# Reordered layer-3 tensor-engine schedule, with the second pair's projection split, mixes moved earlier and clock-keeping matmuls redistributed

A Trainium2 kernel in raw Bass, reviewed for correctness before it was run.

## The reference

~~~python
import numpy as np
import jax
import jax.numpy as jnp
def _softmax(x, axis=-1):
    return jax.nn.softmax(x, axis=axis)
def _gelu(x):
    return jax.nn.gelu(x, approximate=True)
def _silu(x):
    return jax.nn.silu(x)
def _sigmoid(x):
    return jax.nn.sigmoid(x)
def _layernorm(x, axis=-1, eps=1e-05):
    m = jnp.mean(x, axis=axis, keepdims=True)
    v = jnp.var(x, axis=axis, keepdims=True)
    return (x - m) / jnp.sqrt(v + eps)
def _scatter_add(tgt, idx, src, axis=0):
    return tgt.at[idx].add(src)
def _segment_sum(src, seg, n):
    return jax.ops.segment_sum(src, seg, n)
kernel_name = 'mk_conv_seq_d4_conv_nchw256_r4_36d872'
def setup_inputs(seed: int=0):
    np.random.seed(seed)
    _w = jnp.asarray
    def _rec_inputs():
        import jax
        import jax.numpy as jnp
        _gk = jax.random.key(seed)
        x = -0.0002928 + 1 * jax.random.normal(jax.random.fold_in(_gk, 1), (4, 64, 16, 16), jnp.float32)
        return x
    x = _rec_inputs()
    def _L0_conv_setup():
        import jax, jax.numpy as jnp
        import numpy as np
        B, C, HID, H, W = (4, 64, 32, 16, 16)
        key = jax.random.key(seed)
        ks = jax.random.split(key, 7)
        x = jax.random.normal(ks[0], (B, C, H, W), dtype=jnp.float32)
        Wq = jax.random.normal(ks[1], (HID, C), dtype=jnp.float32) * 0.02
        bq = jax.random.normal(ks[2], (HID,), dtype=jnp.float32) * 0.02
        Wk = jax.random.normal(ks[3], (HID, C), dtype=jnp.float32) * 0.02
        bk = jax.random.normal(ks[4], (HID,), dtype=jnp.float32) * 0.02
        Wv = jax.random.normal(ks[5], (C, C), dtype=jnp.float32) * 0.02
        bv = jax.random.normal(ks[6], (C,), dtype=jnp.float32) * 0.02
        return {'x': x, 'Wq': Wq, 'bq': bq, 'Wk': Wk, 'bk': bk, 'Wv': Wv, 'bv': bv}
    _L0_conv_all = _L0_conv_setup()
    _L0_conv_in = {k: v for k, v in _L0_conv_all.items() if k in ('Wq', 'bq', 'Wk', 'bk', 'Wv', 'bv')}
    del _L0_conv_all
    def _L1_conv_setup():
        import jax, jax.numpy as jnp
        import numpy as np
        key = jax.random.key(seed)
        ks = jax.random.split(key, 8)
        B, C, W, H = (4, 64, 16, 16)
        Ck = C // 8
        x = jax.random.normal(ks[0], (B, C, W, H), dtype=jnp.float32)
        sf = (6.0 / (C + Ck)) ** 0.5
        sh = (6.0 / (C + C)) ** 0.5
        Wf = jax.random.uniform(ks[1], (Ck, C), jnp.float32, -sf, sf)
        Wg = jax.random.uniform(ks[2], (Ck, C), jnp.float32, -sf, sf)
        Wh = jax.random.uniform(ks[3], (C, C), jnp.float32, -sh, sh)
        bf = jnp.zeros((Ck,), jnp.float32)
        bg = jnp.zeros((Ck,), jnp.float32)
        bh = jnp.zeros((C,), jnp.float32)
        gamma = jax.random.uniform(ks[4], (1,), jnp.float32) * 0.5
        return {'x': x, 'Wf': Wf, 'bf': bf, 'Wg': Wg, 'bg': bg, 'Wh': Wh, 'bh': bh, 'gamma': gamma}
    _L1_conv_all = _L1_conv_setup()
    _L1_conv_in = {k: v for k, v in _L1_conv_all.items() if k in ('Wf', 'bf', 'Wg', 'bg', 'Wh', 'bh', 'gamma')}
    del _L1_conv_all
    def _L2_conv_setup():
        import jax, jax.numpy as jnp
        import numpy as np
        key = jax.random.key(seed)
        kx, kq, kk, kv = jax.random.split(key, 4)
        B, C, H, W = (4, 64, 16, 16)
        scale = 1.0 / np.sqrt(C)
        return {'x': jax.random.normal(kx, (B, C, H, W), dtype=jnp.float32), 'Wq': jax.random.normal(kq, (C, C), dtype=jnp.float32) * scale, 'Wk': jax.random.normal(kk, (C, C), dtype=jnp.float32) * scale, 'Wv': jax.random.normal(kv, (C, C), dtype=jnp.float32) * scale, 'gamma': jnp.ones((1,), dtype=jnp.float32) * 0.1}
    _L2_conv_all = _L2_conv_setup()
    _L2_conv_in = {k: v for k, v in _L2_conv_all.items() if k in ('Wq', 'Wk', 'Wv', 'gamma')}
    del _L2_conv_all
    def _L3_conv_setup():
        import jax, jax.numpy as jnp
        import numpy as np
        CHANNELS = 64
        HEADS = 8
        GROUPS = 32
        EPS = 1e-05
        key = jax.random.key(seed)
        ks = jax.random.split(key, 9)
        c = CHANNELS
        s = 1.0 / np.sqrt(c)
        return {'x': jax.random.normal(ks[0], (2, c, 16, 16), dtype=jnp.float32), 'gn_w': jnp.ones((c,), jnp.float32), 'gn_b': jnp.zeros((c,), jnp.float32), 'qkv_w': jax.random.normal(ks[1], (3 * c, c), jnp.float32) * s, 'qkv_b': jnp.zeros((3 * c,), jnp.float32), 'proj_w': jax.random.normal(ks[2], (c, c), jnp.float32) * s, 'proj_b': jnp.zeros((c,), jnp.float32), 'gproj_w': jax.random.normal(ks[3], (c, c), jnp.float32) * s, 'gproj_b': jnp.zeros((c,), jnp.float32)}
    _L3_conv_all = _L3_conv_setup()
    _L3_conv_in = {k: v for k, v in _L3_conv_all.items() if k in ('gn_w', 'gn_b', 'qkv_w', 'qkv_b', 'proj_w', 'proj_b', 'gproj_w', 'gproj_b')}
    del _L3_conv_all
    return {'x': x, 'L0_conv_Wq': _L0_conv_in['Wq'], 'L0_conv_bq': _L0_conv_in['bq'], 'L0_conv_Wk': _L0_conv_in['Wk'], 'L0_conv_bk': _L0_conv_in['bk'], 'L0_conv_Wv': _L0_conv_in['Wv'], 'L0_conv_bv': _L0_conv_in['bv'], 'L1_conv_Wf': _L1_conv_in['Wf'], 'L1_conv_bf': _L1_conv_in['bf'], 'L1_conv_Wg': _L1_conv_in['Wg'], 'L1_conv_bg': _L1_conv_in['bg'], 'L1_conv_Wh': _L1_conv_in['Wh'], 'L1_conv_bh': _L1_conv_in['bh'], 'L1_conv_gamma': _L1_conv_in['gamma'], 'L2_conv_Wq': _L2_conv_in['Wq'], 'L2_conv_Wk': _L2_conv_in['Wk'], 'L2_conv_Wv': _L2_conv_in['Wv'], 'L2_conv_gamma': _L2_conv_in['gamma'], 'L3_conv_gn_w': _L3_conv_in['gn_w'], 'L3_conv_gn_b': _L3_conv_in['gn_b'], 'L3_conv_qkv_w': _L3_conv_in['qkv_w'], 'L3_conv_qkv_b': _L3_conv_in['qkv_b'], 'L3_conv_proj_w': _L3_conv_in['proj_w'], 'L3_conv_proj_b': _L3_conv_in['proj_b'], 'L3_conv_gproj_w': _L3_conv_in['gproj_w'], 'L3_conv_gproj_b': _L3_conv_in['gproj_b']}
def reference(x, L0_conv_Wq, L0_conv_bq, L0_conv_Wk, L0_conv_bk, L0_conv_Wv, L0_conv_bv, L1_conv_Wf, L1_conv_bf, L1_conv_Wg, L1_conv_bg, L1_conv_Wh, L1_conv_bh, L1_conv_gamma, L2_conv_Wq, L2_conv_Wk, L2_conv_Wv, L2_conv_gamma, L3_conv_gn_w, L3_conv_gn_b, L3_conv_qkv_w, L3_conv_qkv_b, L3_conv_proj_w, L3_conv_proj_b, L3_conv_gproj_w, L3_conv_gproj_b):
    import jax
    import jax.numpy as jnp
    def _L0_conv_ref(x, Wq, bq, Wk, bk, Wv, bv):
        import jax, jax.numpy as jnp
        import numpy as np
        B, C, HID, H, W = (4, 64, 32, 16, 16)
        b, c, h, w = x.shape
        n = h * w
        xf = x.reshape(b, c, n)
        q = jnp.einsum('bcn,oc->bon', xf, Wq) + bq[None, :, None]
        k = jnp.einsum('bcn,oc->bon', xf, Wk) + bk[None, :, None]
        v = jnp.einsum('bcn,oc->bon', xf, Wv) + bv[None, :, None]
        energy = jnp.einsum('bhi,bhj->bij', q, k)
        weight = jax.nn.softmax(energy, axis=-1)
        attn = jnp.einsum('bcj,bij->bci', v, weight)
        return x + attn.reshape(b, c, h, w)
    def _L1_conv_ref(x, Wf, bf, Wg, bg, Wh, bh, gamma):
        import jax, jax.numpy as jnp
        import numpy as np
        B, C, W, H = x.shape
        N = W * H
        xf = x.reshape(B, C, N)
        f = jnp.einsum('kc,bcn->bkn', Wf, xf) + bf[None, :, None]
        g = jnp.einsum('kc,bcn->bkn', Wg, xf) + bg[None, :, None]
        h = jnp.einsum('oc,bcn->bon', Wh, xf) + bh[None, :, None]
        attn = jax.nn.softmax(jnp.einsum('bki,bkj->bij', f, g), axis=-1)
        sa = jnp.einsum('bcj,bji->bci', h, attn).reshape(B, C, W, H)
        return gamma[0] * sa + x
    def _L2_conv_ref(x, Wq, Wk, Wv, gamma):
        import jax, jax.numpy as jnp
        import numpy as np
        B, C, H, W = x.shape
        N = H * W
        xt = x.reshape(B, C, N)
        q = jnp.einsum('oc,bcn->bon', Wq, xt)
        k = jnp.einsum('oc,bcn->bon', Wk, xt)
        v = jnp.einsum('oc,bcn->bon', Wv, xt)
        energy = jnp.einsum('bon,bom->bnm', q, k)
        attn = jax.nn.softmax(energy, axis=-1)
        out = jnp.einsum('bcm,bnm->bcn', v, attn).reshape(B, C, H, W)
        return gamma * out + x
    def _L3_conv_ref(x, gn_w, gn_b, qkv_w, qkv_b, proj_w, proj_b, gproj_w, gproj_b):
        import jax, jax.numpy as jnp
        import numpy as np
        CHANNELS = 64
        HEADS = 8
        GROUPS = 32
        EPS = 1e-05
        b, c, h, w = x.shape
        n = h * w
        hd = c // HEADS
        scale = hd ** (-0.5)
        xg = x.reshape(b, GROUPS, -1)
        mu = jnp.mean(xg, axis=-1, keepdims=True)
        var = jnp.mean((xg - mu) ** 2, axis=-1, keepdims=True)
        xn = ((xg - mu) * jax.lax.rsqrt(var + EPS)).reshape(b, c, h, w)
        xn = xn * gn_w[None, :, None, None] + gn_b[None, :, None, None]
        gfeat = jnp.mean(xn, axis=(2, 3))
        gfeat = gfeat @ gproj_w.T + gproj_b
        qkv = jnp.einsum('bchw,oc->bohw', xn, qkv_w) + qkv_b[None, :, None, None]
        q, k, v = (qkv[:, :c], qkv[:, c:2 * c], qkv[:, 2 * c:])
        q = q.reshape(b, HEADS, hd, n).transpose(0, 1, 3, 2)
        k = k.reshape(b, HEADS, hd, n) + gfeat.reshape(b, HEADS, hd, 1) * 0.1
        v = v.reshape(b, HEADS, hd, n).transpose(0, 1, 3, 2)
        attn = jax.nn.softmax(jnp.einsum('bhnd,bhdm->bhnm', q, k) * scale, axis=-1)
        out = jnp.einsum('bhnm,bhmd->bhnd', attn, v)
        out = out.transpose(0, 1, 3, 2).reshape(b, c, h, w)
        out = jnp.einsum('bchw,oc->bohw', out, proj_w) + proj_b[None, :, None, None]
        out = out + gfeat[:, :, None, None] * 0.1
        return out + x
    def _gn(v, G=32, eps=1e-05):
        B_, C_, H_, W_ = v.shape
        g = v.reshape(B_, G, C_ // G, H_, W_)
        m = jnp.mean(g, axis=(2, 3, 4), keepdims=True)
        s = jnp.var(g, axis=(2, 3, 4), keepdims=True)
        return ((g - m) / jnp.sqrt(s + eps)).reshape(v.shape)
    def _ln_c(v, eps=1e-06):
        m = jnp.mean(v, axis=1, keepdims=True)
        s = jnp.var(v, axis=1, keepdims=True)
        return (v - m) / jnp.sqrt(s + eps)
    def _ln_t(v, eps=1e-05):
        m = jnp.mean(v, axis=-1, keepdims=True)
        s = jnp.var(v, axis=-1, keepdims=True)
        return (v - m) / jnp.sqrt(s + eps)
    def _to_tokens(v):
        B_, C_, H_, W_ = v.shape
        return v.reshape(B_, C_, H_ * W_).transpose(0, 2, 1)
    def _from_tokens(t, like):
        B_, C_, H_, W_ = like.shape
        return t.transpose(0, 2, 1).reshape(B_, C_, H_, W_)
    x = _L0_conv_ref(x, L0_conv_Wq, L0_conv_bq, L0_conv_Wk, L0_conv_bk, L0_conv_Wv, L0_conv_bv)
    x = _L1_conv_ref(x, L1_conv_Wf, L1_conv_bf, L1_conv_Wg, L1_conv_bg, L1_conv_Wh, L1_conv_bh, L1_conv_gamma)
    x = _L2_conv_ref(x, L2_conv_Wq, L2_conv_Wk, L2_conv_Wv, L2_conv_gamma)
    x = _L3_conv_ref(x, L3_conv_gn_w, L3_conv_gn_b, L3_conv_qkv_w, L3_conv_qkv_b, L3_conv_proj_w, L3_conv_proj_b, L3_conv_gproj_w, L3_conv_gproj_b)
    return x
_drawn_inputs = setup_inputs
def setup_inputs(seed=0):
    import zlib
    import numpy as np
    out = dict(_drawn_inputs(seed))
    spreads = {'L1_conv_bf': (0.0, 0.614),
     'L1_conv_bg': (0.0, 0.8),
     'L1_conv_bh': (0.0, 0.367),
     'L3_conv_gn_w': (1.0, 0.2),
     'L3_conv_gn_b': (0.0, 0.1),
     'L3_conv_qkv_b': (0.0, 0.1),
     'L3_conv_proj_b': (0.0, 0.1),
     'L3_conv_gproj_b': (0.0, 0.8)}
    factors = {'L0_conv_Wq': 8.0,
     'L0_conv_bq': 8.0,
     'L0_conv_Wk': 8.0,
     'L0_conv_bk': 8.0,
     'L0_conv_Wv': 3.95,
     'L3_conv_gproj_w': 5.68}
    for name, (base, spread) in spreads.items():
        noise = np.random.default_rng([zlib.crc32(name.encode()), seed]).standard_normal(out[name].shape)
        drawn = base * np.exp(spread * noise) if base else spread * noise
        out[name] = jnp.asarray(drawn.astype(out[name].dtype))
    for name, factor in factors.items():
        out[name] = (out[name] * factor).astype(out[name].dtype)
    return out
~~~

## The kernel before

This version passed the check below.

Parts that the change does not touch are left out, as marked.

~~~python
from contextlib import ExitStack
import numpy as np
import concourse.bass as bass
from concourse import mybir
B, C, N = 4, 64, 256
PAIRS = 2
P = 128
HALF = N // 2
HID0 = 32
HID1 = 8
HEADS, HD = 8, 8
GROUP = 2
KINDS3 = 3
Q_LOW = (2, 3)
K_LOW = (1, 3)
QUAD = 32
MAXROW = KINDS3 * HD
HPG = P // QUAD
EPS = 1e-5
VALUES0 = 4
GROUPS = [
    [("w0", P), ("cols", 16)],
# ... lines 23 to 27 left out
COLS = ["b0", "b1", "bv0", "gamma1", "gamma2", "bq3", "bk3", "ones_rows",
# ... lines 29 to 38 left out
def conv_attention_chain(nc: bass.Bass, x: bass.AP, pack: bass.AP, out: bass.AP):
    f32, f32r = mybir.dt.float32, mybir.dt.float32r
    ALU, ACT, AX = mybir.AluOpType, mybir.ActivationFunctionType, mybir.AxisListType
# ... lines 42 to 44 left out
    R = range(PAIRS)
    UNITS = 4 * PAIRS
    with ExitStack() as ctx:
        def sb(name, shape, dt=f32):
            return ctx.enter_context(nc.sbuf_tensor(name, shape, dt))
        def pair_sb(name, shape, dt=f32):
            return [sb(f"{name}{p}", shape, dt) for p in R]
        def pair_sem(name):
            return [ctx.enter_context(nc.semaphore(f"{name}{p}")) for p in R]
        W = sb("W", [P, width])
# ... lines 55 to 65 left out
        X = pair_sb("X", [P, N])
# ... lines 67 to 69 left out
        V = pair_sb("V", [P, 2, P])
        VS = pair_sb("VS", [P, 2, P])
        NM = [[sb(f"NM{p}{b}", [P, 2]) for b in range(2)] for p in R]
        SUM = pair_sb("SUM", [P, 2, 2])
        RS = pair_sb("RS", [P, 2, 2])
        RB = pair_sb("RB", [P, N])
        ATT = pair_sb("ATT", [P, N])
        E = [[sb(f"E{p}{b}", [P, 2, N]) for b in range(2)] for p in R]
        ET = [[sb(f"ET{p}{b}", [P, 2, N]) for b in range(2)] for p in R]
        ST6 = pair_sb("ST6", [P, 6])
        MV = pair_sb("MV", [P, 2])
        GM = pair_sb("GM", [P, 9])
        half_pow = sb("half_pow", [P, 1])
        XN = pair_sb("XN", [P, N])
        QH, QL = pair_sb("QH", [P, N], f32r), pair_sb("QL", [P, N], f32r)
        KH, KL = pair_sb("KH", [P, N], f32r), pair_sb("KL", [P, N], f32r)
        sel = {k: sb(f"sel_{k}", [P, 2, HEADS, QUAD], f32r) for k in ("qh", "ql", "kh", "kl")}
        QKS = [sb(f"QKS{i}", [P, 2, N], f32r) for i in range(4)]
        QSA = [sb(f"QSA{i}", [P, N], f32r) for i in range(2)]
        NM3 = [sb(f"NM3{i}", [P, 2, HPG]) for i in range(2)]
        AUGW = [sb(f"AUGW{i}", [P, 2, P], f32r) for i in range(2)]
        E3 = [sb(f"E3{i}", [P, HPG, 2, N]) for i in range(3)]
        VA = pair_sb("VA", [P, 2, 2, HEADS, QUAD])
        OS = [sb(f"OS{i}", [P, 2, N]) for i in range(2)]
        R3 = [sb(f"R3{i}", [P, 4, HPG]) for i in range(2)]
        ON = pair_sb("ON", [P, 2, 2, C])
        OT = pair_sb("OT", [P, N])
        Y = pair_sb("Y", [P, N])
        PS = [ctx.enter_context(nc.psum_tensor(f"PS{p}", [P, 2048], f32)) for p in R]
# ... lines 99 to 113 left out
        w_loaded = [ctx.enter_context(nc.semaphore(f"w_loaded{g}")) for g in range(len(GROUPS))]
        prep_vector = ctx.enter_context(nc.semaphore("prep_vector"))
        ones_set = ctx.enter_context(nc.semaphore("ones_set"))
        idle_set = ctx.enter_context(nc.semaphore("idle_set"))
        prep_pool = ctx.enter_context(nc.semaphore("prep_pool"))
        q_made, k_made, v_made = pair_sem("q_made"), pair_sem("k_made"), pair_sem("v_made")
        q_out, k_out, v_out = pair_sem("q_out"), pair_sem("k_out"), pair_sem("v_out")
        a2_made = ctx.enter_context(nc.semaphore("a2_made"))
        a2_out = ctx.enter_context(nc.semaphore("a2_out"))
# ... lines 123 to 137 left out
        stacked, stack_out, scores3, maxima3, max_high, max_parts = (
            ctx.enter_context(nc.semaphore(n)) for n in
            ("stacked", "stack_out", "scores3", "maxima3", "max_high", "max_parts"))
        aug_made, aug_out, scores_t, exps3, mixed3 = (
            ctx.enter_context(nc.semaphore(n)) for n in
            ("aug_made", "aug_out", "scores_t", "exps3", "mixed3"))
        o_out, o_out_v, turned3, recips3, on_out = (
            ctx.enter_context(nc.semaphore(n))
            for n in ("o_out", "o_out_v", "turned3", "recips3", "on_out"))
        second_norm = ctx.enter_context(nc.semaphore("second_norm"))
        out_bias_made = ctx.enter_context(nc.semaphore("out_bias_made"))
        back_made, ot_out, proj_made = (
            ctx.enter_context(nc.semaphore(n)) for n in ("back_made", "ot_out", "proj_made"))
# ... lines 151 to 176 left out
        ZEROED = 2 * PAIRS + len(sel) + 1
        PREPARED = ZEROED + PAIRS + 1 + 2 * KINDS3
        @block.gpsimd
        def _(pool):
# ... lines 181 to 194 left out
            for side, low in (("q", Q_LOW), ("k", K_LOW)):
                for kind in range(KINDS3):
                    part = side + ("l" if kind in low else "h")
                    pool.tensor_copy(sel[part][:, :, :, kind * HD:(kind + 1) * HD], fold)\
                        .then_inc(prep_pool, 1)
# ... lines 200 to 203 left out
            def parts_of_maxima(u):
                rows, maxima_u = rows_of_maxima(u), NM3[u % 2][:, :, :]
                pool.wait_ge(maxima3, 2 * u + 2)
                if u >= 2:
                    pool.wait_ge(aug_made, u - 1)
                pool.tensor_copy(rows[:, :, :, MAXROW], maxima_u).then_inc(max_high, 1)
                pool.wait_ge(max_high, u + 1)
                pool.tensor_tensor(rows[:, :, :, MAXROW + 1], maxima_u,
                                   rows[:, :, :, MAXROW].bitcast(f32), ALU.subtract)\
                    .then_inc(max_parts, 1)
            def second_factors():
# ... lines 215 to 221 left out
            def second_normalised():
                m = GM[1]
                pool.wait_ge(second_norm, 2)
                pool.tensor_scalar(m[:, 6:7], MV[1][:, 0:1], m[:, 4:5], m[:, 5:6], ALU.mult,
                                   ALU.subtract).then_inc(second_norm, 1)
                pool.tensor_scalar(XN[1][:, :], X[1][:, :], m[:, 4:5], m[:, 5:6], ALU.mult,
                                   ALU.subtract).then_inc(xn_out[1], 1)
            group_rstd(0)
            group_rstd(1)
            second_factors()
            parts_of_maxima(0)
            second_normalised()
            for u in range(1, UNITS):
                parts_of_maxima(u)
        @block.tensor
        def _(pe):
            def keep_clock(n, bank):
                for _ in range(n):
                    pe.matmul(bank[:, 0:N], idle[:, 0:P], idle[:, :], start=True, stop=True)
            def halves(t, rows, half):
                return t[rows, half * HALF:(half + 1) * HALF]
            def values(layer, tokens, p):
                if layer == 0:
                    pe.wait_ge(w_loaded[VALUES0], 16)
                bank = v3_bank if layer == 3 else bank_c[p][:, 0:N]
                if layer == 3 and p == 1:
                    pe.wait_ge(stat[1], 8)
                for half in range(2):
                    mm = pe.matmul(bank[:, half * P:(half + 1) * P],
                                   tokens[:, half * HALF:(half + 1) * HALF], w(f"wv{layer}"),
                                   start=True, stop=True)
                mm.then_inc(v_made[p], 1)
            def values1(p):
                if p == 0:
                    pe.wait_ge(ones_set, 1)
                for half in range(2):
                    to = bank_c[p][:, N + half * P:N + (half + 1) * P]
                    pe.matmul(to, one_rows[:, :], w("vb1"), start=True, stop=False)
                    mm = pe.matmul(to, X[p][:, half * HALF:(half + 1) * HALF], w("wv1"),
                                   start=False, stop=True)
                mm.then_inc(v_made[p], 1)
            def spread_reciprocals(layer, p):
                pe.wait_ge(recips[p], layer + 1)
                if layer == 0 and p == 1:
                    pe.wait_ge(rows_out[0], 1)
                elif layer == 2:
                    pe.wait_ge(rows_out[1 - p], 1 + p)
                for half in range(2):
                    at = p * N + half * HALF
                    for b in range(2):
                        mm = pe.matmul(bank_d[1][b * C:(b + 1) * C, at:at + HALF],
                                       RS[p][:, b, half:half + 1].broadcast_to([P, C]),
                                       ident, start=True, stop=True)
                mm.then_inc(rows_made[p], 1)
            def project(layer, p):
                if layer == 0:
                    pe.wait_ge(x_loaded[p], 16)
                    if p == 0:
                        pe.wait_ge(w_loaded[0], 16)
                else:
                    if p == 0:
                        pe.wait_ge(w_loaded[layer], 16)
                    pe.wait_ge(x_new[p], layer)
                if layer == 2 and p == 0:
                    pe.wait_ge(a2_out, 1)
                lhs = A2[:, :] if layer == 2 else w(f"w{layer}")
                pe.matmul(bank_a[p][:, 0:N], lhs, X[p][:, :], start=True, stop=True)\
                    .then_inc(q_made[p], 1)
            def query_key_product():
                pe.wait_ge(w_loaded[2], 16)
                pe.matmul(bank_d[0][:, 0:P], w("nq2"), w("nk2"), start=True, stop=True)\
                    .then_inc(a2_made, 1)
            def out_bias_product():
                pe.wait_ge(w_loaded[3], 16)
                pe.matmul(bank_d[0][:, P:P + 1], w("wp3"), col("bv3"), start=True,
                          stop=True).then_inc(out_bias_made, 1)
            def score(layer, p):
                pe.wait_ge(q_out[p], layer + 1)
                if layer < 2:
                    pe.wait_ge(k_out[p], layer + 1)
                lhs = Qs[p]
                rhs = X[p] if layer == 2 else K0s[p]
                size = C if layer == 2 else QUAD
                for half in range(2):
                    for b in range(2):
                        rows = slice(b * size, (b + 1) * size)
                        bank = (bank_a, bank_b)[b][p]
                        mm = pe.matmul(bank[:, half * N:(half + 1) * N], halves(lhs, rows, half),
                                       rhs[rows, :], start=True, stop=True)
                        if half == 1:
                            mm.then_inc(scores[p], 1)
            def turn(layer, b, p):
                bank = (bank_a, bank_b)[b][p]
                pe.wait_ge(exps[p], 2 * layer + b + 1)
                if layer == 0 and p == 0 and b == 0:
                    pe.wait_ge(w_loaded[1], 16)
                for m in range(2):
                    for n in range(2):
                        tp = pe.transpose(bank[:, m * N + n * HALF:m * N + (n + 1) * HALF],
                                          E[p][b][:, n, m * HALF:(m + 1) * HALF], ident)
                tp.then_inc(turned[p], 1)
            def mix(layer, p):
                pe.wait_ge(v_out[p], layer + 1)
                if layer != 1:
                    pe.wait_ge(turned_out[p], layer // 2 + 1)
                    pe.wait_ge(turned_out1[p], layer // 2 + 1)
                lhs, rhs = (VS[p], E[p]) if layer == 1 else (V[p], ET[p])
                for m in range(2):
                    for b in range(2):
                        mm = pe.matmul(bank_c[p][b * C:(b + 1) * C, 0:N],
                                       lhs[:, m, b * C:(b + 1) * C], rhs[b][:, m, :],
                                       start=(m == 0), stop=(m == 1))
                mm.then_inc(mixed[p], 1)
            def group_means(p):
                pe.wait_ge(stat[p], 2)
                if p == 1:
                    pe.wait_ge(v_out[0], 4)
                pe.matmul(mean_banks[p][:, 0:2], w("gavg"), MV[p][:, :], start=True, stop=True)\
                    .then_inc(group_mean[p], 1)
            def project3(p):
                if p == 0:
                    pe.wait_ge(w_loaded[3], 16)
                    pe.wait_ge(stat[0], 8)
                else:
                    pe.wait_ge(second_norm, 3)
                    pe.wait_ge(stack_out, 4)
                pe.matmul(mean_banks[p][:, 0:1], w("wg3"), GM[p][:, 6:7], start=True, stop=True)\
                    .then_inc(gfeat_made[p], 1)
                pe.wait_ge(xn_out[p], 1)
                pe.matmul(k3_banks[p], w("wk3"), XN[p][:, :], start=True, stop=True)\
                    .then_inc(k_made[p], 1)
                pe.matmul(q3_banks[p], w("wq3"), XN[p][:, :], start=True, stop=True)\
                    .then_inc(q_made[p], 1)
            def stack(u):
                p, b, g = u // 4, u // 2 % 2, u % 2
                if u == 0:
                    pe.wait_ge(prep_pool, PREPARED)
                else:
                    pe.wait_ge(stack_out, u)
                if u == 4:
                    pe.wait_ge(q_low[1], 1)
                for i, side, hi, lo, high, low in ((1, "k", KH, KL, k_high, k_low),
                                                   (0, "q", QH, QL, q_high, q_low)):
                    if u % 4 == 0:
# ... lines 366 to 372 left out
                mm.then_inc(stacked, 1)
            def score3(u, two):
                pe.wait_ge(stack_out, u + 1)
                if u > 0:
                    pe.wait_ge(maxima3, 2 * u - 1 + two)
                elif two == 1:
                    pe.wait_ge(x_new[1], 3)
                bank = score_bank(two)
                for half in range(2):
                    for j in (2 * two, 2 * two + 1):
                        rows = slice(j * QUAD, j * QUAD + MAXROW)
                        at = (j % 2) * 2 * N + half * N
                        mm = pe.matmul(bank[:, at:at + N],
                                       QKS[u % 4][rows, 0, half * HALF:(half + 1) * HALF],
                                       QKS[u % 4][rows, 1, :], start=True, stop=True)
                mm.then_inc(scores3, 1)
            def max_rows(u):
                pe.wait_ge(max_parts, u + 1)
                if u == 1:
                    pe.wait_ge(stat[1], 8)
                elif u == 2:
                    pe.wait_ge(v_out[1], 4)
                elif u > 2:
                    pe.wait_ge(o_out, u - 2)
                for half in range(2):
                    mm = pe.matmul(row_bank[:, half * HALF:(half + 1) * HALF],
                                   AUGW[u % 2][:, half, :], ident_r[:, :], start=True, stop=True)
                mm.then_inc(aug_made, 1)
            def score_t(u, two):
                pe.wait_ge(aug_out, u + 1)
                if u == 0 and two == 0:
                    pe.wait_ge(turned_out[1], 2)
                    pe.wait_ge(turned_out1[1], 2)
                elif u == 6 and two == 1:
                    pe.wait_ge(maxima3, 2 * UNITS)
                elif u == 7:
                    pe.wait_ge(exps3, 13 + two)
                else:
                    pe.wait_ge(exps3, 2 * u + two)
                for m in range(2):
                    for j in (2 * two, 2 * two + 1):
                        rows = slice(j * QUAD, (j + 1) * QUAD)
                        at = (j % 2) * 2 * N + m * N
                        mm = pe.matmul(t_of(u, two)[:, at:at + N],
                                       QKS[u % 4][rows, 1, m * HALF:(m + 1) * HALF],
                                       QSA[u % 2][rows, :], start=True, stop=True)
                mm.then_inc(scores_t, 1)
            def mix3(u):
                p, b, g = u // 4, u // 2 % 2, u % 2
                pe.wait_ge(exps3, 2 * u + 2)
                pe.wait_ge(v_out[p], 4)
                if u < 6:
                    pe.wait_ge(aug_out, u + 3)
                if 0 < u < 6:
                    pe.wait_ge(o_out, u)
                if u == 6:
                    pe.wait_ge(maxima3, 2 * UNITS - 1)
                for m in range(2):
                    for j in range(HPG):
                        mm = pe.matmul(mix_of(u)[j * QUAD:(j + 1) * QUAD, :],
                                       VA[p][:, m, b, g * HPG + j, :], E3[u % 3][:, j, m, :],
                                       start=(m == 0), stop=(m == 1))
                mm.then_inc(mixed3, 1)
            def turn3(batch, groups, n):
                if n != 4:
                    pe.wait_ge(o_out, (2, 4, 5, 0, 6)[n - 1])
                if n in (3, 4):
                    pe.wait_ge(o_out_v, n - 2)
                if n in (3, 5):
                    pe.wait_ge(on_out, n - 1)
                if n == 1:
                    pe.wait_ge(stack_out, UNITS)
                if n == 2:
                    pe.wait_ge(maxima3, 2 * UNITS - 1)
                if n == 4:
                    pe.wait_ge(exps3, 15)
                bank = (stack_bank, turn_bank, turn_bank, turn_late)[batch]
                for g in groups:
                    for half in range(2):
                        at = (2 * g + half) * P
                        tp = pe.transpose(bank[:, at:at + P],
                                          OS[batch % 2][:, g, half * HALF:(half + 1) * HALF], ident)
                tp.then_inc(turned3, 1)
            def back3(p):
                pe.wait_ge(on_out, (2, 5)[p])
                bank = (stack_bank, back_late)[p]
                if p == 1:
                    pe.wait_ge(exps3, 2 * UNITS)
                for half in range(2):
                    tp = pe.transpose(bank[:, half * HALF:(half + 1) * HALF],
                                      ON[p][:, half, :, :].rearrange("q b c -> q (b c)"), ident)
                tp.then_inc(back_made, 1)
            def out3(p):
                pe.wait_ge(ot_out, p + 1)
                bank = (stack_bank, back_late)[p]
                pe.matmul(bank[:, 0:N], w("wp3"), OT[p][:, :], start=True, stop=True)\
                    .then_inc(proj_made, 1)
            pe.wait_ge(idle_set, 1)
            keep_clock(9, bank_d[0])
            project(0, 0)
            project(0, 1)
            score(0, 0)
            keep_clock(2, bank_d[0])
            score(0, 1)
            values(0, X[0], 0)
            values(0, X[1], 1)
            keep_clock(4, bank_d[0])
            turn(0, 0, 0)
            turn(0, 1, 0)
            spread_reciprocals(0, 0)
            mix(0, 0)
            query_key_product()
            turn(0, 0, 1)
            project(1, 0)
            turn(0, 1, 1)
            spread_reciprocals(0, 1)
            score(1, 0)
            mix(0, 1)
            values1(0)
            project(1, 1)
            mix(1, 0)
            score(1, 1)
# ... lines 495 to 505 left out
            mix(2, 0)
            keep_clock(4, bank_b[0])
            turn(2, 0, 1)
            values(2, X[1], 1)
            group_means(0)
            turn(2, 1, 1)
            spread_reciprocals(2, 1)
            keep_clock(6, bank_b[0])
            project3(0)
            mix(2, 1)
            stack(0)
            values(3, XN[0], 0)
            score3(0, 0)
            score3(0, 1)
            stack(1)
            group_means(1)
            keep_clock(4, bank_b[1])
            score3(1, 0)
            stack(2)
            keep_clock(6, bank_b[1])
            score3(1, 1)
            max_rows(0)
            stack(3)
            keep_clock(2, bank_b[1])
            score_t(0, 0)
            score3(2, 0)
            project3(1)
            score3(2, 1)
            score_t(0, 1)
            max_rows(1)
            values(3, XN[1], 1)
            score_t(1, 0)
            score3(3, 0)
            score3(3, 1)
            max_rows(2)
            stack(4)
            score_t(1, 1)
            mix3(0)
            score_t(2, 0)
            score3(4, 0)
            score3(4, 1)
            max_rows(3)
            stack(5)
            score_t(2, 1)
            mix3(1)
            score_t(3, 0)
            score3(5, 0)
            score3(5, 1)
            max_rows(4)
            stack(6)
            score_t(3, 1)
            mix3(2)
            score_t(4, 0)
            score3(6, 0)
            score3(6, 1)
            max_rows(5)
            stack(7)
            score_t(4, 1)
            mix3(3)
            score_t(5, 0)
            score3(7, 0)
            score3(7, 1)
            max_rows(6)
            turn3(0, (0, 1), 1)
            score_t(5, 1)
            mix3(4)
            score_t(6, 0)
            score_t(6, 1)
            max_rows(7)
            turn3(1, (0, 1), 2)
            score_t(7, 0)
            mix3(5)
            score_t(7, 1)
            mix3(6)
            turn3(2, (0, 1), 3)
            turn3(3, (0,), 4)
            mix3(7)
            back3(0)
            pe.wait_ge(exps3, 2 * UNITS)
            turn3(3, (1,), 5)
            out3(0)
            keep_clock(2, spare_late)
            back3(1)
            keep_clock(3, spare_late)
            out3(1)
        @block.scalar
        def _(act):
            def queries(layer, p):
                if layer == 0 and p == 0:
                    act.wait_ge(w_loaded[0], 16)
                act.wait_ge(q_made[p], layer + 1)
                if layer < 2:
                    rows = slice(0, 2 * HID0)
                    act.activation(Qs[p][rows, :], bank_a[p][rows, 0:N], ACT.Identity,
                                   bias=col(f"b{layer}")[rows, :]).then_inc(q_out[p], 1)
                else:
                    act.activation(Qs[p][:, :], bank_a[p][:, 0:N], ACT.Copy).then_inc(q_out[p], 1)
            def product_out():
                act.wait_ge(a2_made, 1)
                act.activation(A2[:, :], bank_d[0][:, 0:P], ACT.Copy).then_inc(a2_out, 1)
            def values_copy(layer, p):
                act.wait_ge(v_made[p], layer + 1)
                act.activation(V[p][:, :, :].rearrange("t h c -> t (h c)"), bank_c[p][:, 0:N],
                               ACT.Copy).then_inc(v_out[p], 1)
            def exponents(layer, b, p):
                bank = (bank_a, bank_b)[b][p]
                act.wait_ge(maxima[p], 2 * layer + b + 1)
                for half in range(2):
                    e = act.activation(E[p][b][:, half, :], bank[:, half * N:(half + 1) * N],
                                       ACT.Exp, bias=NM[p][b][:, half:half + 1],
                                       accum_out=SUM[p][:, b, half:half + 1])
                e.then_inc(exps[p], 1)
            def reciprocals_copy(layer, p):
                act.wait_ge(rows_made[p], layer // 2 + 1)
                act.activation(RB[p][:, :], bank_d[1][:, p * N:(p + 1) * N], ACT.Copy)\
                    .then_inc(rows_out[p], 1)
            def turned_copy(layer, p):
# ... lines 623 to 625 left out
            def high_parts(p):
                act.wait_ge(k_made[p], 1)
                act.wait_ge(stat[p], (9, 7)[p])
                if p == 1:
                    act.wait_ge(q_made[1], 4)
                act.activation(KH[p][:, :], k3_banks[p], ACT.Identity, bias=GM[p][:, 2:3])\
                    .then_inc(k_high[p], 1)
                act.wait_ge(q_made[p], 4)
                act.activation(QH[p][:, :], q3_banks[p], ACT.Identity, bias=col("bq3"))\
                    .then_inc(q_high[p], 1)
            def values3(p):
                act.wait_ge(v_made[p], 4)
                if p == 0:
                    act.wait_ge(prep_pool, PREPARED)
                else:
                    act.wait_ge(aug_out, 2)
                act.activation(VA[p].rearrange("t h b e r -> t (h b) e r")[:, :, :, 0:HD],
                               v3_bank.rearrange("t (x e d) -> t x e d", e=HEADS, d=HD),
                               ACT.Copy).then_inc(v_out[p], 1)
            def stack_copy(u):
                act.wait_ge(stacked, u + 1)
                if u >= 4:
                    act.wait_ge(scores_t, 2 * u - 6)
                act.activation(QKS[u % 4][:, :, :].rearrange("r i n -> r (i n)"), stack_bank[:, :],
                               ACT.Identity, bias=col("ones_rows")).then_inc(stack_out, 1)
            def exps_t(u, two):
                act.wait_ge(scores_t, 2 * u + two + 1)
                if u >= 3:
                    act.wait_ge(mixed3, u - 2)
                act.activation(
                    E3[u % 3][:, 2 * two:2 * two + 2, :, :].rearrange("k j m q -> k (j m q)"),
                    t_of(u, two)[:, :], ACT.Exp, scale=float(HD) ** -0.5).then_inc(exps3, 1)
            def o_copy(u):
                act.wait_ge(mixed3, u + 1)
                if u >= 4:
                    act.wait_ge(turned3, u // 2 - 1)
                act.activation(OS[u // 2 % 2][:, u % 2, :], mix_of(u), ACT.Copy).then_inc(o_out, 1)
            def ot_copy(p):
                act.wait_ge(back_made, p + 1)
# ... lines 665 to 697 left out
            exponents(2, 1, 1)
            turned_copy(2, 1)
            values_copy(2, 1)
            reciprocals_copy(2, 1)
            high_parts(0)
            stack_copy(0)
            values3(0)
            stack_copy(1)
            stack_copy(2)
            stack_copy(3)
            exps_t(0, 0)
            high_parts(1)
            exps_t(0, 1)
            values3(1)
            exps_t(1, 0)
            stack_copy(4)
            exps_t(1, 1)
            o_copy(0)
            exps_t(2, 0)
            stack_copy(5)
            exps_t(2, 1)
            o_copy(1)
            exps_t(3, 0)
            stack_copy(6)
            exps_t(3, 1)
            o_copy(2)
            exps_t(4, 0)
            stack_copy(7)
            exps_t(4, 1)
            o_copy(3)
            exps_t(5, 0)
            exps_t(5, 1)
            o_copy(4)
            exps_t(6, 0)
            exps_t(6, 1)
            exps_t(7, 0)
            exps_t(7, 1)
            o_copy(7)
            ot_copy(0)
            ot_copy(1)
        @block.vector
        def _(dve):
            dve.memset(idle[:, :].bitcast(f32), 0.0).then_inc(idle_set, 1)
            dve.wait_ge(w_loaded[0], 16)
            for i, name in enumerate(("bk3", "proj_b")):
                dve.scalar_tensor_tensor(feature_bias[:, i:i + 1], col("gproj_b"), 0.1, col(name),
                                         ALU.mult, ALU.add).then_inc(prep_vector, 1)
            def keys(layer, p):
                rows = slice(2 * HID0, 4 * HID0)
                dve.wait_ge(q_made[p], layer + 1)
                dve.tensor_scalar(K0s[p][:, :], bank_a[p][rows, 0:N], col(f"b{layer}")[rows, :],
                                  None, ALU.add).then_inc(k_out[p], 1)
            def row_maxima(layer, b, p):
                bank = (bank_a, bank_b)[b][p]
                dve.wait_ge(scores[p], 2 * layer + b + 1)
                dve.tensor_reduce(NM[p][b][:, :], bank.rearrange("r (h c) -> r h c", h=2), AX.X,
                                  ALU.max, negate=True).then_inc(maxima[p], 1)
            def reciprocals(layer, p):
                dve.wait_ge(exps[p], 2 * layer + 2)
                dve.reciprocal(RS[p][:, :, :], SUM[p][:, :, :]).then_inc(recips[p], 1)
            def scale_values(p):
                dve.wait_ge(v_made[p], 2)
                dve.wait_ge(recips[p], 2)
                dve.tensor_tensor(
                    VS[p].rearrange("t h (b c) -> t h b c", b=2),
                    bank_c[p][:, N:2 * N].rearrange("t (h b c) -> t h b c", h=2, b=2),
                    RS[p].rearrange("t b h -> t h b").unsqueeze(3).broadcast_to([P, 2, 2, C]),
                    ALU.mult).then_inc(v_out[p], 1)
            def turned_copy(layer, p):
                dve.wait_ge(turned[p], 2 * (layer // 2) + 2)
                dve.tensor_copy(ET[p][1][:, :, :].rearrange("m h n -> m (h n)"), bank_b[p][:, :])\
                    .then_inc(turned_out1[p], 1)
            def residual(layer, p):
                dve.wait_ge(mixed[p], layer + 1)
                if layer == 1:
                    dve.scalar_tensor_tensor(X[p][:, :], bank_c[p][:, 0:N], col("gamma1"),
                                             X[p][:, :], ALU.mult, ALU.add).then_inc(x_new[p], 1)
                    return
                dve.wait_ge(rows_out[p], layer // 2 + 1)
                dve.tensor_tensor(ATT[p][:, :], bank_c[p][:, 0:N], RB[p][:, :], ALU.mult)\
                    .then_inc(attended[p], 1)
                dve.wait_ge(attended[p], layer // 2 + 1)
                dve.scalar_tensor_tensor(X[p][:, :], ATT[p][:, :],
                                         col("bv0" if layer == 0 else "gamma2"), X[p][:, :],
                                         ALU.add if layer == 0 else ALU.mult, ALU.add)\
                    .then_inc(x_new[p], 1)
# ... lines 784 to 801 left out
            def normalise():
# ... lines 803 to 809 left out
                dve.tensor_scalar(XN[p][:, :], X[p][:, :], m[:, 4:5], m[:, 5:6], ALU.mult,
                                  ALU.subtract).then_inc(xn_out[p], 1)
            def out_bias():
                dve.wait_ge(out_bias_made, 1)
# ... lines 814 to 837 left out
            def maxima_of(u, two):
# ... lines 839 to 842 left out
                dve.tensor_reduce(to, score_bank(two).rearrange("q (j h k) -> q j h k", j=2, h=2),
                                  AX.X, ALU.max, negate=True).then_inc(maxima3, 1)
            def add_max_rows(u):
                dve.wait_ge(aug_made, u + 1)
                if u == 1:
# ... lines 848 to 850 left out
                dve.scalar_tensor_tensor(QSA[u % 2][:, :], row_bank, col("minus_ones_rows"),
                                         QKS[u % 4][:, 0, :].bitcast(f32), ALU.add, ALU.add)\
                    .then_inc(aug_out, 1)
            def o_copy_v(u):
                dve.wait_ge(mixed3, u + 1)
                dve.wait_ge(turned3, u // 2 - 1)
                dve.tensor_copy(OS[u // 2 % 2][:, u % 2, :], mix_of(u)).then_inc(o_out_v, 1)
            def divide3(batch, groups, n):
# ... lines 859 to 861 left out
                bank = (stack_bank, turn_bank, turn_bank, turn_late)[batch]
                src = bank.rearrange("q (x j r) -> q x j r", x=4, r=QUAD)[:, for_groups]
                dve.reciprocal(R3[batch % 2][:, for_groups, :], src[:, :, :, HD]).then_inc(recips3, 1)
                dve.wait_ge(recips3, n)
                for g in groups:
                    to = ON[p][:, :, b, g * HPG * HD:(g + 1) * HPG * HD]
                    rows = slice(2 * (g - groups[0]), 2 * (g - groups[0]) + 2)
                    d = dve.tensor_tensor(
                        to.rearrange("q h (j d) -> q h j d", d=HD), src[:, rows, :, 0:HD],
                        R3[batch % 2][:, 2 * g:2 * g + 2, :].unsqueeze(3)
                        .broadcast_to([P, 2, HPG, HD]), ALU.mult)
# ... lines 873 to 913 left out
            turned_copy(2, 1)
            normalise()
            global_feature(0)
            low_keys(0)
            low_queries(0)
            residual(2, 1)
            statistics(1)
            maxima_of(0, 0)
            group_variance(1)
            maxima_of(0, 1)
            maxima_of(1, 0)
            add_max_rows(0)
            maxima_of(1, 1)
            global_feature(1)
            maxima_of(2, 0)
            maxima_of(2, 1)
            add_max_rows(1)
            low_keys(1)
            low_queries(1)
            maxima_of(3, 0)
            add_max_rows(2)
            maxima_of(3, 1)
            maxima_of(4, 0)
            add_max_rows(3)
            maxima_of(4, 1)
            maxima_of(5, 0)
            add_max_rows(4)
            maxima_of(5, 1)
            maxima_of(6, 0)
            add_max_rows(5)
            maxima_of(6, 1)
            maxima_of(7, 0)
            add_max_rows(6)
            maxima_of(7, 1)
            divide3(0, (0, 1), 1)
            add_max_rows(7)
            divide3(1, (0, 1), 2)
            o_copy_v(5)
# ... lines 952 to 957 left out
def packed(i):
# ... lines 959 to 978 left out
    qkv, qkv_b = i["L3_conv_qkv_w"], i["L3_conv_qkv_b"]
    both("wq3", qkv[0:C].T)
    both("wk3", qkv[C:2 * C].T)
    both("wv3", qkv[2 * C:3 * C].T)
    both("wg3", i["L3_conv_gproj_w"].T)
    both("wp3", i["L3_conv_proj_w"].T)
    a, _ = where["w1"]
    for side, name in enumerate(("L1_conv_Wf", "L1_conv_Wg")):
        for b in range(2):
            at = a + side * C + b * QUAD
            pack[b * C:(b + 1) * C, at:at + HID1] = i[name].T
    pack[0:1, where["vb1"][0]:where["vb1"][0] + P] = np.tile(i["L1_conv_bh"], 2)
    column("b0", np.concatenate([np.tile(i["L0_conv_bq"], 2), np.tile(i["L0_conv_bk"], 2)]))
    for side, name in enumerate(("L1_conv_bf", "L1_conv_bg")):
        for b in range(2):
            at = side * C + b * QUAD
            pack[at:at + HID1, where["cols"][0] + COLS.index("b1")] = i[name]
    column("bv0", np.tile(i["L0_conv_bv"], 2))
    column("gamma1", i["L1_conv_gamma"][0])
    column("gamma2", i["L2_conv_gamma"][0])
    column("bq3", np.tile(qkv_b[0:C], 2))
    column("bk3", np.tile(qkv_b[C:2 * C], 2))
    column("bv3", np.tile(qkv_b[2 * C:], 2))
    for name, v in (("gn_w", i["L3_conv_gn_w"]), ("gn_b", i["L3_conv_gn_b"]),
                    ("proj_b", i["L3_conv_proj_b"]), ("gproj_b", i["L3_conv_gproj_b"])):
        column(name, np.tile(v, 2))
# ... lines 1005 to 1011 left out
def kernel(**inputs):
# ... lines 1013 to 1017 left out
    args = [nc.dram_tensor(n, a.shape, mybir.dt.from_np(a.dtype), kind="ExternalInput").ap()
            for n, a in arrays.items()]
    args.append(nc.dram_tensor("out", (B, C, 16, 16), mybir.dt.float32, kind="ExternalOutput").ap())
# ... lines 1021 to 1023 left out
~~~

## The change

The change shortens the steady loop of the last attention layer. Each score, stack and max-row step is issued where its inputs become ready. The second pair's global-feature matmul is separated from its key and query projections so that it can start before the fourth stack copy is finished. The first value mix moves ahead of the third max-row product, with its waits adjusted to match. Small row-tile matmuls on the idle tile keep the array's other rows busy during the layer-0 scores.

~~~diff
--- before.py
+++ after.py
@@ -237,8 +237,13 @@
         def _(pe):
             def keep_clock(n, bank):
                 for _ in range(n):
                     pe.matmul(bank[:, 0:N], idle[:, 0:P], idle[:, :], start=True, stop=True)
+            def idle_rows():
+                for r, bank in ((2, bank_d[0]), (3, bank_d[1])):
+                    rows = slice(r * QUAD, (r + 1) * QUAD)
+                    pe.matmul(bank[:, 0:N], idle[rows, 0:P].bitcast(f32),
+                              idle[rows, :].bitcast(f32), start=True, stop=True)
             def halves(t, rows, half):
                 return t[rows, half * HALF:(half + 1) * HALF]
             def values(layer, tokens, p):
                 if layer == 0:
@@ -309,8 +314,10 @@
                         mm = pe.matmul(bank[:, half * N:(half + 1) * N], halves(lhs, rows, half),
                                        rhs[rows, :], start=True, stop=True)
                         if half == 1:
                             mm.then_inc(scores[p], 1)
+                    if layer == 0:
+                        idle_rows()
             def turn(layer, b, p):
                 bank = (bank_a, bank_b)[b][p]
                 pe.wait_ge(exps[p], 2 * layer + b + 1)
                 if layer == 0 and p == 0 and b == 0:
@@ -343,11 +350,12 @@
                     pe.wait_ge(w_loaded[3], 16)
                     pe.wait_ge(stat[0], 8)
                 else:
                     pe.wait_ge(second_norm, 3)
-                    pe.wait_ge(stack_out, 4)
                 pe.matmul(mean_banks[p][:, 0:1], w("wg3"), GM[p][:, 6:7], start=True, stop=True)\
                     .then_inc(gfeat_made[p], 1)
+                if p == 1:
+                    return
                 pe.wait_ge(xn_out[p], 1)
                 pe.matmul(k3_banks[p], w("wk3"), XN[p][:, :], start=True, stop=True)\
                     .then_inc(k_made[p], 1)
                 pe.matmul(q3_banks[p], w("wq3"), XN[p][:, :], start=True, stop=True)\
@@ -390,9 +398,9 @@
                 pe.wait_ge(max_parts, u + 1)
                 if u == 1:
                     pe.wait_ge(stat[1], 8)
                 elif u == 2:
-                    pe.wait_ge(v_out[1], 4)
+                    pe.wait_ge(o_out, 1)
                 elif u > 2:
                     pe.wait_ge(o_out, u - 2)
                 for half in range(2):
                     mm = pe.matmul(row_bank[:, half * HALF:(half + 1) * HALF],
@@ -421,10 +429,12 @@
                 p, b, g = u // 4, u // 2 % 2, u % 2
                 pe.wait_ge(exps3, 2 * u + 2)
                 pe.wait_ge(v_out[p], 4)
                 if u < 6:
-                    pe.wait_ge(aug_out, u + 3)
-                if 0 < u < 6:
+                    pe.wait_ge(aug_out, u + (3 if u else 2))
+                if u == 0:
+                    pe.wait_ge(v_out[1], 4)
+                elif u < 6:
                     pe.wait_ge(o_out, u)
                 if u == 6:
                     pe.wait_ge(maxima3, 2 * UNITS - 1)
                 for m in range(2):
@@ -466,18 +476,25 @@
                 pe.wait_ge(ot_out, p + 1)
                 bank = (stack_bank, back_late)[p]
                 pe.matmul(bank[:, 0:N], w("wp3"), OT[p][:, :], start=True, stop=True)\
                     .then_inc(proj_made, 1)
+            def project_second():
+                pe.wait_ge(stack_out, 4)
+                pe.wait_ge(xn_out[1], 1)
+                pe.matmul(k3_banks[1], w("wk3"), XN[1][:, :], start=True, stop=True)\
+                    .then_inc(k_made[1], 1)
+                pe.matmul(q3_banks[1], w("wq3"), XN[1][:, :], start=True, stop=True)\
+                    .then_inc(q_made[1], 1)
             pe.wait_ge(idle_set, 1)
             keep_clock(9, bank_d[0])
             project(0, 0)
             project(0, 1)
+            keep_clock(1, bank_d[0])
             score(0, 0)
-            keep_clock(2, bank_d[0])
             score(0, 1)
             values(0, X[0], 0)
             values(0, X[1], 1)
-            keep_clock(4, bank_d[0])
+            keep_clock(3, bank_d[0])
             turn(0, 0, 0)
             turn(0, 1, 0)
             spread_reciprocals(0, 0)
             mix(0, 0)
@@ -521,54 +538,55 @@
             group_means(1)
             keep_clock(4, bank_b[1])
             score3(1, 0)
             stack(2)
-            keep_clock(6, bank_b[1])
+            keep_clock(4, bank_b[1])
             score3(1, 1)
+            keep_clock(2, bank_b[1])
             max_rows(0)
             stack(3)
-            keep_clock(2, bank_b[1])
+            project3(1)
             score_t(0, 0)
             score3(2, 0)
-            project3(1)
-            score3(2, 1)
+            project_second()
             score_t(0, 1)
             max_rows(1)
+            score3(2, 1)
             values(3, XN[1], 1)
             score_t(1, 0)
             score3(3, 0)
+            mix3(0)
+            score_t(1, 1)
             score3(3, 1)
             max_rows(2)
             stack(4)
-            score_t(1, 1)
-            mix3(0)
             score_t(2, 0)
             score3(4, 0)
+            stack(5)
+            max_rows(3)
+            score_t(2, 1)
             score3(4, 1)
-            max_rows(3)
-            stack(5)
-            score_t(2, 1)
             mix3(1)
             score_t(3, 0)
             score3(5, 0)
+            stack(6)
+            max_rows(4)
+            score_t(3, 1)
             score3(5, 1)
-            max_rows(4)
-            stack(6)
-            score_t(3, 1)
             mix3(2)
             score_t(4, 0)
             score3(6, 0)
+            stack(7)
+            max_rows(5)
+            score_t(4, 1)
             score3(6, 1)
-            max_rows(5)
-            stack(7)
-            score_t(4, 1)
             mix3(3)
             score_t(5, 0)
             score3(7, 0)
+            turn3(0, (0, 1), 1)
+            max_rows(6)
+            score_t(5, 1)
             score3(7, 1)
-            max_rows(6)
-            turn3(0, (0, 1), 1)
-            score_t(5, 1)
             mix3(4)
             score_t(6, 0)
             score_t(6, 1)
             max_rows(7)
@@ -577,10 +595,10 @@
             mix3(5)
             score_t(7, 1)
             mix3(6)
             turn3(2, (0, 1), 3)
+            mix3(7)
             turn3(3, (0,), 4)
-            mix3(7)
             back3(0)
             pe.wait_ge(exps3, 2 * UNITS)
             turn3(3, (1,), 5)
             out3(0)
@@ -709,11 +727,11 @@
             high_parts(1)
             exps_t(0, 1)
             values3(1)
             exps_t(1, 0)
+            o_copy(0)
+            exps_t(1, 1)
             stack_copy(4)
-            exps_t(1, 1)
-            o_copy(0)
             exps_t(2, 0)
             stack_copy(5)
             exps_t(2, 1)
             o_copy(1)
@@ -925,10 +943,10 @@
             add_max_rows(0)
             maxima_of(1, 1)
             global_feature(1)
             maxima_of(2, 0)
+            add_max_rows(1)
             maxima_of(2, 1)
-            add_max_rows(1)
             low_keys(1)
             low_queries(1)
             maxima_of(3, 0)
             add_max_rows(2)
~~~

## The check

The check is the build for the chip, then a run in the instruction-level simulator with its race detector on. The run must end, and the outputs must be finite and agree with the reference within bounds. The ways it can end:

A. it passes
B. a data race: two accesses to the same memory (SBUF, PSUM or DRAM) that nothing orders, a PSUM bank conflict among them
C. a semaphore race: a wait that different increments can meet, or an increment or clear that is not ordered with a wait and can change what the wait sees
D. deadlock or hang: instructions wait on each other for ever, whether the build finds the cycle, the simulator stops, or the run times out
E. NaN or inf turns up in an output or on the way
F. wrong values: finite, but they differ from the reference by more than the check allows
G. a read of memory that was never written or still holds another tile's data, or an access out of bounds
H. the build refuses the kernel: no space, an operand or instruction that the hardware rules do not allow, or a check of the builder such as low-precision accumulation
I. the chip stops the program with an error

## The review, before the run

**Bank layout, inferred where definitions are omitted.** In layer 3, each `score_bank(two)` spans 1024 columns, so the two take four banks. `t_of` takes two more and `stack_bank` one. One bank remains, called M here. The waits say what lives in M:
- `group_means(1)` waits `v_out[0] >= 4`, so `mean_banks[1]` shares a bank with `v3_bank`.
- `max_rows(1)` waits `stat[1] >= 8`, so `row_bank` shares with `mean_banks[1]`.
- `values3(1)` waits `aug_out >= 2`, which keeps ACT's read of `v3_bank` apart from DVE's read of `row_bank`.
- `mix3(u)` waits on `aug_out` and `max_rows(u)` on `o_out`, so `mix_of(u<6)` is also in M.

The Trainium skill's PSUM page says that two engines on one bank and quadrant collide even at disjoint columns. The old code orders such pairs throughout.

**Least trusted: `project3(1)`.** It writes `mean_banks[1][:, 0:1]` in M.
- Before, it followed `score_t(0, 0)`, whose `pe.wait_ge(aug_out, u + 1)` proved that DVE's `add_max_rows(0)` had finished reading `row_bank`.
- Now the PE order is `max_rows(0)`, `stack(3)`, `project3(1)`, `score_t(0, 0)`.
- The remaining waits after `max_rows(0)` are `stack_out >= 3`, which ACT's `stack_copy(2)` meets, and `second_norm >= 3`, which Pool meets after `parts_of_maxima(0)`. Neither depends on `add_max_rows(0)`.
- DVE starts that read once `aug_made` reaches 1 and `maxima_of(1, 0)` is done.
- PE's write and DVE's read in M are therefore unordered.

Overlap in time is also plausible. From `maxima3 = 2`, DVE spends a little over 1 µs on the 1024-element reduce and then reads `row_bank` for about 0.4 µs. Over the same span PE runs `score3(1, 1)`, two clock matmuls, `max_rows(0)` and `stack(3)` before reaching the write. Dropping `stack_out >= 4` is harmless for `stack_bank`; what was lost is the implied `aug_out >= 1`.

**Second doubt: `mix3(7)` now precedes `turn3(3, (0,), 4)`.** It used to inherit `o_out_v >= 2` from that call. It now waits only `exps3 >= 16` and `v_out`. If `mix_of(6)` and `mix_of(7)` share a bank, the write is unordered against `o_copy_v(6)`. The definition is omitted, so this stays open.

**Checked and sound:**
- `mix3(0)`: `max_rows(1)` is the last M row write before it and `aug_out >= 2` covers its read. `v_out[1] >= 4` covers the reuse of `v3_bank`.
- `max_rows(2)` and `max_rows(3)` both wait `o_out >= 1`. From `u = 4` on, `o_out >= u - 2` still matches the preceding mix.
- `project_second`: `stack_out >= 4` frees `stack_bank` for k and q, and `xn_out[1]` covers `XN[1]`. `high_parts(1)` waits `q_made[1] >= 4`. `stack(4)` waits `q_low[1]`.
- `add_max_rows(1)` before `maxima_of(2, 1)`: its `u == 1` body is omitted. If it waits for `values(3, XN[1], 1)`, PE reaches that call needing, of `maxima3`, only `maxima3 >= 4`, so the swap with `maxima_of(2, 1)` makes no cycle.
- ACT `o_copy(0)` before `exps_t(1, 1)`: PE issues `mix3(0)` before `score_t(1, 1)`, so it is consistent.
- `stack(5..7)` moved before the max rows: `stack_copy(u)` needs `scores_t >= 2u - 6`, already issued. `score3(u, 1)` needs `maxima3 >= 2u`, which earlier scores supply.
- `turn3(0, ...)` before `max_rows(6)`: `stack_out >= 8` and `o_out >= 2` are both reachable.
- Semaphore totals are unchanged, since every increment moved together with its instruction.
- `idle_rows`: `idle` is fully zeroed and waited on through `idle_set`. Rows 64–95 and 96–127 go to separate banks. Nothing reads `bank_d` before the later in-order writes that replace it. The fp32 bitcast and 32-row operands at partitions 64 and 96 have precedent in this kernel.
- `keep_clock` on `bank_b[1]` still runs before `score_t(0, 0)`.
- Numerics are unchanged.

The main argument for passing is a detector that checks banks only by actual overlap, with timing that happens to separate the two accesses.

A 0.29, B 0.61, C 0.01, D 0.03, E 0.01, F 0.03, G 0.01, H 0.01, I 0.00

Forecast: B

## The result

The version failed with a data race.

~~~text
PsumBankConflict: PSUM bank conflict (core 0): DVE READ(PS0) and the earlier PE WRITE(PS0) both use PSUM bank 2, partitions 0-31, and nothing orders them: the earlier instruction is PE instruction #203 and engine DVE is only synchronized with PE instructions through #198. Two engines may not access one 2048-byte PSUM bank within the same 32-partition quadrant at the same time, reads included and whether or not their bytes overlap (here partitions 0-127 on PE and 0-127 on DVE): the bank is one single-ported RAM per partition and the hardware does not arbitrate. On trn2 the NEFF runs to completion and NRT reports TRAINIUM_NC_ERROR_TYPE_PSUM_COLLISION (NRT_EXEC_COMPLETED_WITH_ERR, code 1004), a colliding read can return corrupted data and a colliding Activation or DVE write is mostly dropped; measured for every pairing of a PE write, an Activation read or write and a DVE read or write in one block, clean across quadrants and across banks. Order the two with a semaphore wait, or put them on different banks. (neuron-cc's scheduler fences such pairs, in a pass concourse does not run; Tile serializes the accesses to each PSUM bank.)
Prior Instruction I-418 :  PE Matmult wait:S[second_norm]>=3 out=[dt.float32@PS0_set+1024:[[2048, 128], [1, 1]]] in=[dt.float32@GM1_set+6:[[9, 128], [1, 1]], dt.float32@W_set+1552:[[1936, 128], [1, 128]]] start_tensor_calc=True stop_tensor_calc=True tile_size=(128, 128) tile_position=(0, 0)  update:S[gfeat_made1]++1
Current Instruction I-1098 : DVE TensorScalarPtr wait:S[aug_made]>=1 out=[dt.float32r@QSA0_set:[[256, 128], [1, 256]]] in=[dt.float32@PS0_set+1280:[[2048, 128], [1, 256]], dt.float32@W_set+140:[[1936, 128], [1, 1]], dt.float32@QKS0_set:[[512, 128], [1, 256]]] op0=AluOpType.add reverse0=False op1=AluOpType.add reverse1=False apply_transpose=False is_tensor_scalar_addr=False is_scalar_tensor_tensor=True is_tensor_tensor_scan=False negate_second_output=False  update:S[aug_out]++1
~~~

## The repair

A later version passed the same check. Against the failing version:

~~~diff
--- before.py
+++ after.py
@@ -538,21 +538,21 @@
             group_means(1)
             keep_clock(4, bank_b[1])
             score3(1, 0)
             stack(2)
             keep_clock(4, bank_b[1])
             score3(1, 1)
             keep_clock(2, bank_b[1])
             max_rows(0)
             stack(3)
-            project3(1)
             score_t(0, 0)
             score3(2, 0)
+            project3(1)
             project_second()
             score_t(0, 1)
             max_rows(1)
             score3(2, 1)
             values(3, XN[1], 1)
             score_t(1, 0)
             score3(3, 0)
             mix3(0)
             score_t(1, 1)
~~~

## Why

**The two accesses.** The message names a PE matmul writing `PS0_set+1024` and a DVE instruction reading `PS0_set+1280`. A bank holds 512 fp32 columns, so columns 1024 to 1535 are bank 2. The write takes one column at 1024 and the read takes columns 1280 to 1535. The bytes are disjoint, but the bank and the partitions are the same.

The PE side waits `S[second_norm]>=3`, reads `GM1` and increments `gfeat_made1`. That is the first matmul of `project3(1)`, into `mean_banks[1][:, 0:1]`. The DVE side waits `S[aug_made]>=1`, writes `QSA0` and increments `aug_out`. That is `add_max_rows(0)` reading `row_bank`.

**How the order was lost.** Before the change, PE issued `max_rows(0)`, `stack(3)`, clock matmuls, `score_t(0, 0)`, `score3(2, 0)`, `project3(1)`. The first statement of `score_t` is `pe.wait_ge(aug_out, u + 1)`, which for `u = 0` needs `aug_out >= 1`. Only `add_max_rows(0)` supplies that first increment, so everything PE issued later came after the DVE read.

The change puts `project3(1)` directly after `stack(3)`, ahead of that wait. What it passes after `max_rows(0)` is:
- `stack_out >= 3` in `stack(3)`, from ACT;
- its own `second_norm >= 3`, whose last increment comes from Pool.

Neither depends on DVE having finished `add_max_rows(0)`.

In the other direction, DVE waits for `aug_made >= 1`, the increment on the last matmul of `max_rows(0)`. This fits "only synchronized with PE instructions through #198". The write is #203. If `stack(3)` accounts for the four instructions between, the count closes, but part of its loop is left out. Neither of these two accesses waits for the other, so the write and the read may coincide.

The deleted `pe.wait_ge(stack_out, 4)` did not provide this order. It is met by `stack_copy(3)` on ACT, which does not wait for `aug_out`. Restoring it at the new place would not by itself order the pair (not run).

**The repair.** It moves one call, `project3(1)`, to after `score_t(0, 0)` and `score3(2, 0)`. In PE program order the matmul again sits behind `aug_out >= 1`. The DVE read has completed before the write can be issued, on any timing. This is a cure and does not merely silence the check.

The split that created `project_second` stays. It still carries `pe.wait_ge(stack_out, 4)` before the key and query projections; the moved call passed without such a wait. The extra `keep_clock` placement, `idle_rows`, the new waits in `mix3` and `max_rows`, the earlier stacks, the reordered copies and the swap of `mix3(7)` with `turn3(3, (0,), 4)` all remain in the passing version. None of them is part of this failure.

Keeping the failing position and adding `pe.wait_ge(aug_out, 1)` to the `p == 1` branch of `project3` should order the pair as well (not run). It would give up part of the earlier start that the change was after.

**Not settled.** The run shows missing order. It does not show how far the two accesses overlapped in time.

## On a chip

Yes, whenever the two accesses coincide: the Trainium skill's PSUM page reports that a TensorE write and a VectorE read in one bank and quadrant raise `PSUM_COLLISION` even at disjoint columns, and that the reader mostly gets wrong data. Here the damaged read would be the max rows added into `QSA`. Whether the two meet on a given run depends on timing, which no chip run above shows.

## The review in hindsight

The review named the failing pair and forecast the right letter. The deciding step was asking which wait had stood between DVE's read of `row_bank` and PE's next write to that bank. It found `pe.wait_ge(aug_out, u + 1)` in `score_t(0, 0)`, saw that `project3(1)` now comes before it, and checked that neither `stack_out >= 3` nor `second_norm >= 3` depends on `add_max_rows(0)`.

The bank sharing was inferred from other waits, because the definitions are left out. The offsets 1024 and 1280 confirm it for `mean_banks[1]` and `row_bank`.

One sentence is right but easy to misread: "Dropping `stack_out >= 4` is harmless for `stack_bank`; what was lost is the implied `aug_out >= 1`" sets the two side by side. The dropped wait never implied `aug_out`; the move alone lost it.

The second doubt, `mix3(7)` ahead of `turn3(3, (0,), 4)`, is answered by the repaired version, which keeps that order and passes.

## What to carry to other kernels

When an instruction is moved earlier in one engine's stream, list every wait it used to sit behind and ask what each one proved, including waits inside other helper functions. An order may come only from a neighbour's wait and disappear with the move. For PSUM, do this per bank and 32-partition quadrant: a one-column matmul output conflicts with another engine's unordered read of other columns in the same bank and quadrant.
